# The route from the joint Q/V projection bank through the transpose to the V rows in stage A

A Trainium2 kernel in raw Bass, reviewed for correctness before it was run.

## The reference

~~~python
import numpy as np
import jax
import jax.numpy as jnp
def _softmax(x, axis=-1):
    return jax.nn.softmax(x, axis=axis)
def _gelu(x):
    return jax.nn.gelu(x, approximate=True)
def _silu(x):
    return jax.nn.silu(x)
def _sigmoid(x):
    return jax.nn.sigmoid(x)
def _layernorm(x, axis=-1, eps=1e-05):
    m = jnp.mean(x, axis=axis, keepdims=True)
    v = jnp.var(x, axis=axis, keepdims=True)
    return (x - m) / jnp.sqrt(v + eps)
def _scatter_add(tgt, idx, src, axis=0):
    return tgt.at[idx].add(src)
def _segment_sum(src, seg, n):
    return jax.ops.segment_sum(src, seg, n)
kernel_name = 'mk_seq_preln_d1_jaxref_r4_1eb070'
def setup_inputs(seed: int=0):
    np.random.seed(seed)
    _w = jnp.asarray
    def _L0_attn_setup():
        import jax, jax.numpy as jnp
        import numpy as np
        import math
        B, N, E, D = (4, 2048, 256, 64)
        key = jax.random.key(seed)
        kx, kq, kk, kv, ko = jax.random.split(key, 5)
        x = jax.random.normal(kx, (B, N, E), dtype=jnp.float32)
        wq = jnp.sign(jax.random.normal(kq, (D, E), dtype=jnp.float32)) / math.sqrt(E)
        wk = jnp.sign(jax.random.normal(kk, (D, E), dtype=jnp.float32)) / math.sqrt(E)
        wv = jnp.sign(jax.random.normal(kv, (D, E), dtype=jnp.float32)) / math.sqrt(E)
        wo = jnp.sign(jax.random.normal(ko, (E, D), dtype=jnp.float32)) / math.sqrt(D)
        return {'x': x, 'wq': wq, 'wk': wk, 'wv': wv, 'wo': wo}
    _L0_attn_in = _L0_attn_setup()
    def _L0_ffn_setup():
        import jax, jax.numpy as jnp
        import numpy as np
        from jax import lax
        H = 256
        E = 8
        E_MLP = E - 4
        TOP_K = 2
        I = 128
        KC = 4
        SHARED_SCALE = 1.0
        key = jax.random.key(seed)
        ks = jax.random.split(key, 8)
        B, S = (4, 1024)
        s_h = 1.0 / np.sqrt(H)
        s_i = 1.0 / np.sqrt(I)
        return {'hidden_states': jax.random.normal(ks[0], (B, S, H), dtype=jnp.float32), 'Wr': jax.random.normal(ks[1], (H, E), dtype=jnp.float32) * s_h, 'router_bias': jnp.zeros((E,), dtype=jnp.float32), 'Wg': jax.random.normal(ks[2], (E_MLP, H, I), dtype=jnp.float32) * s_h, 'Wu': jax.random.normal(ks[3], (E_MLP, H, I), dtype=jnp.float32) * s_h, 'Wd': jax.random.normal(ks[4], (E_MLP, I, H), dtype=jnp.float32) * s_i, 'conv_w': jax.random.normal(ks[5], (KC, 1, H), dtype=jnp.float32) * (1.0 / np.sqrt(KC)), 'conv_b': jnp.zeros((H,), dtype=jnp.float32)}
    _L0_ffn_in = _L0_ffn_setup()
    _d = {'L0_attn_x': _L0_attn_in['x'], 'L0_attn_wq': _L0_attn_in['wq'], 'L0_attn_wk': _L0_attn_in['wk'], 'L0_attn_wv': _L0_attn_in['wv'], 'L0_attn_wo': _L0_attn_in['wo'], 'L0_ffn_Wr': _L0_ffn_in['Wr'], 'L0_ffn_router_bias': _L0_ffn_in['router_bias'], 'L0_ffn_Wg': _L0_ffn_in['Wg'], 'L0_ffn_Wu': _L0_ffn_in['Wu'], 'L0_ffn_Wd': _L0_ffn_in['Wd'], 'L0_ffn_conv_w': _L0_ffn_in['conv_w'], 'L0_ffn_conv_b': _L0_ffn_in['conv_b']}
    _x0 = _d['L0_attn_x']
    _d['L0_attn_x'] = jax.random.normal(jax.random.fold_in(jax.random.key(seed), 1), (8, 2048, 256), dtype=_x0.dtype)
    del _x0
    return _d
def reference(L0_attn_x, L0_attn_wq, L0_attn_wk, L0_attn_wv, L0_attn_wo, L0_ffn_Wr, L0_ffn_router_bias, L0_ffn_Wg, L0_ffn_Wu, L0_ffn_Wd, L0_ffn_conv_w, L0_ffn_conv_b):
    def _L0_attn_ref(x, wq, wk, wv, wo):
        import jax, jax.numpy as jnp
        import numpy as np
        import math
        B, N, E, D = (4, 2048, 256, 64)
        Q = jnp.einsum('bne,de->bnd', x, wq)
        K = jnp.einsum('bne,de->bnd', x, wk)
        V = jnp.einsum('bne,de->bnd', x, wv)
        energy = jnp.einsum('bnd,bne->bde', K, V)
        context = jnp.einsum('bnd,bde->bne', Q, energy)
        context = context * jnp.asarray(math.sqrt(3.0 / D), dtype=context.dtype)
        out = jnp.einsum('bnd,ed->bne', context, wo)
        return out
    def _L0_ffn_ref(hidden_states, Wr, router_bias, Wg, Wu, Wd, conv_w, conv_b):
        import jax, jax.numpy as jnp
        import numpy as np
        from jax import lax
        H = 256
        E = 8
        E_MLP = E - 4
        TOP_K = 2
        I = 128
        KC = 4
        SHARED_SCALE = 1.0
        B, S, Hd = hidden_states.shape
        T = B * S
        x = hidden_states.reshape(T, Hd)
        scores = jax.nn.sigmoid(x @ Wr)
        _, idx = lax.top_k(scores + router_bias, TOP_K)
        w = jnp.take_along_axis(scores, idx, axis=-1)
        w = w / (jnp.sum(w, axis=-1, keepdims=True) + 1e-09)
        cw = jnp.zeros((T, E), dtype=x.dtype).at[jnp.arange(T)[:, None], idx].add(w)
        g = jnp.einsum('th,ehi->tei', x, Wg)
        u = jnp.einsum('th,ehi->tei', x, Wu)
        hid = jax.nn.silu(g) * u
        mlp_out = jnp.einsum('tei,eih->teh', hid, Wd)
        routed = jnp.einsum('te,teh->th', cw[:, :E_MLP], mlp_out)
        routed = routed + cw[:, E_MLP:E_MLP + 1] * x
        routed = routed + cw[:, E_MLP + 2:E_MLP + 3] * x
        routed = routed + cw[:, E_MLP + 3:E_MLP + 4] * jax.nn.relu(x)
        routed = routed.reshape(B, S, Hd)
        shared = lax.conv_general_dilated(hidden_states, conv_w, window_strides=(1,), padding=[(KC - 1, 0)], dimension_numbers=('NHC', 'HIO', 'NHC'), feature_group_count=Hd) + conv_b
        return routed + SHARED_SCALE * shared
    x = L0_attn_x
    x = x + _L0_attn_ref(_layernorm(x, axis=-1), L0_attn_wq, L0_attn_wk, L0_attn_wv, L0_attn_wo)
    x = x + _L0_ffn_ref(_layernorm(x, axis=-1), L0_ffn_Wr, L0_ffn_router_bias, L0_ffn_Wg, L0_ffn_Wu, L0_ffn_Wd, L0_ffn_conv_w, L0_ffn_conv_b)
    return x
_drawn_inputs = setup_inputs
def setup_inputs(seed=0):
    import zlib
    import numpy as np
    out = dict(_drawn_inputs(seed))
    spreads = {'L0_ffn_router_bias': (0.0, 0.8), 'L0_ffn_conv_b': (0.0, 0.8)}
    factors = {'L0_ffn_Wr': 8.0,
     'L0_ffn_Wg': 8.0,
     'L0_ffn_Wu': 8.0,
     'L0_ffn_Wd': 8.0,
     'L0_ffn_conv_w': 8.0}
    for name, (base, spread) in spreads.items():
        noise = np.random.default_rng([zlib.crc32(name.encode()), seed]).standard_normal(out[name].shape)
        drawn = base * np.exp(spread * noise) if base else spread * noise
        out[name] = jnp.asarray(drawn.astype(out[name].dtype))
    for name, factor in factors.items():
        out[name] = (out[name] * factor).astype(out[name].dtype)
    return out
~~~

## The kernel before

This version passed the check below.

Parts that the change does not touch are left out, as marked.

~~~python
import math
from contextlib import ExitStack
import concourse.bass as bass
from concourse import mybir
F32 = mybir.dt.float32
F32R = mybir.dt.float32r
U32 = mybir.dt.uint32
ALU = mybir.AluOpType
ACT = mybir.ActivationFunctionType
AXX = mybir.AxisListType.X
P = 128
LAG = {"I": -1, "L": 0, "A": 1, "X": 4, "B": 5, "R": 6, "C": 7, "Y": 8}
UNROLL = 4
EPS_LN = 1e-5
EPS_W = 1e-9
class Step:
    def __init__(self, r, s, groups):
        self.r, self.s, self.groups = r, s, groups
        self.peeled = isinstance(r, int)
    def on(self, stage):
        return not self.peeled or 0 <= UNROLL * self.r + self.s - LAG[stage] < self.groups
    def was_on(self, stage):
# ... lines 23 to 25 left out
    def first(self, stage):
        return (self.s - LAG[stage]) % UNROLL == 0
    def last(self, stage):
        return (self.s - LAG[stage]) % UNROLL == UNROLL - 1
    def group(self, stage):
# ... lines 31 to 46 left out
    def chain(self):
        return self.first("B") and self.on("B")
GU_BANK = [k % 3 for k in range(8)]
def program(nc, x, wq, wkT, wvT, woT, wr, rbias, wg, wu, wd, convwb, cw_rows, out):
    T, H = x.shape
    D = wq.shape[0]
    NE = wr.shape[1]
    EM, _, I = wg.shape
    KC = convwb.shape[1] - 1
    HC = H // P
    TG = 4
    GT = TG * P
    NG = T // GT
    SCALE = math.sqrt(3.0 / D)
    assert D == 64 and I == P and HC == 2 and NG % UNROLL == 0
    ROUNDS = (NG + max(LAG.values())) // UNROLL
    LOOP = (LAG["Y"] // UNROLL, NG // UNROLL)
    x_rows = x.rearrange("(n p) f -> p n f", p=P)
    out_rows = out.rearrange("(n p) f -> p n f", p=P)
    ctx = ExitStack()
    with ctx:
        def sb(name, shape, dt=F32):
            return ctx.enter_context(nc.sbuf_tensor(name, shape, dt))
        def bank(name):
            return ctx.enter_context(nc.psum_tensor(name, [P, 512], F32))
        def sem(name):
            return ctx.enter_context(nc.semaphore(name))
        wq_sb = sb("wq_sb", [D, H])
        wkT_sb = sb("wkT_sb", [P, HC, D])
        wqv = sb("wqv", [P, HC, 2 * D])
        woT_sb = sb("woT_sb", [D, H])
        wr_sb = sb("wr_sb", [P, HC, NE])
        wgu_hi = sb("wgu_hi", [P, 2, EM, HC, I], F32R)
        wgu_lo = sb("wgu_lo", [P, 2, EM, HC, I], F32R)
        wd_hi = sb("wd_hi", [P, EM, H], F32R)
        wd_lo = sb("wd_lo", [P, EM, H], F32R)
        conv_w = sb("conv_w", [P, HC, KC + 1])
        bias8 = sb("bias8", [P, NE])
        ident = sb("ident", [P, P])
        iota_u = sb("iota_u", [P, NE], U32)
        iota_f = sb("iota_f", [P, NE])
        eps_ln = sb("eps_ln", [P, TG])
        zero4 = sb("zero4", [P, TG])
        half_neg = sb("half_neg", [P, TG])
        inv_e = sb("inv_e", [P, TG * NE])
        xa = sb("xa", [P, 2, TG, H])
        stats1 = sb("stats1", [P, TG, 6])
        mv1 = sb("mv1", [P, TG, 2])
        negm1 = sb("negm1", [P, TG])
        rstd1 = sb("rstd1", [P, TG])
        shift1 = sb("shift1", [P, TG])
        xn = sb("xn", [P, 2, TG, H])
        xnT = sb("xnT", [P, HC, GT])
        q_hl = sb("q_hl", [P, 4, GT], F32R)
        vT = sb("vT", [P, GT])
        v_rows = sb("v_rows", [P, TG, D])
        p1 = sb("p1", [P, HC, D])
        et = sb("et", [D, 2, D])
        ff_hi = sb("ff_hi", [P, H], F32R)
        ff_lo = sb("ff_lo", [P, H], F32R)
        acc = sb("acc", [P, 4, TG, H])
        stats2 = sb("stats2", [P, TG, 6])
        mv2 = sb("mv2", [P, TG, 2])
        negm2 = sb("negm2", [P, TG])
        rstd2 = sb("rstd2", [P, TG])
        shift2 = sb("shift2", [P, TG])
        x2 = sb("x2", [P, 2, TG, H])
        PAD = KC - 1
        x2T = sb("x2T", [P, 2, HC, PAD + GT])
        x2T_hi = sb("x2T_hi", [P, 2, HC, GT], F32R)
        x2T_lo = sb("x2T_lo", [P, 2, HC, GT], F32R)
        logits = sb("logits", [P, TG * NE])
        enx = sb("enx", [P, TG * NE])
        den = sb("den", [P, TG * NE])
        score = sb("score", [P, TG, NE])
        biased = sb("biased", [P, TG, NE])
        top8 = sb("top8", [P, TG, 8])
        idx8 = sb("idx8", [P, TG, 8], U32)
        idxf = sb("idxf", [P, TG, 2])
        hot = sb("hot", [P, 2, TG, NE])
        chosen = sb("chosen", [P, TG, NE])
        raw = sb("raw", [P, TG, NE])
        wsum = sb("wsum", [P, TG])
        wsum_eps = sb("wsum_eps", [P, TG])
        winv = sb("winv", [P, TG])
        cw = sb("cw", [P, 2, NE, TG])
        coef = sb("coef", [P, 2, TG])
        cwT = sb("cwT", [EM * TG, P])
        cwb = sb("cwb", [P, 2, EM, GT])
        gate = sb("gate", [P, 2, GT])
        hid = sb("hid", [P, 2, GT])
        hid_hi = sb("hid_hi", [P, 2, GT], F32R)
        hid_lo = sb("hid_lo", [P, 2, GT], F32R)
        conv = sb("conv", [P, HC, GT])
        tick = sb("tick", [1, 1])
        w_stage = cwb[:, :, :, :].rearrange("p a e n -> p (a e n)")
        wg_st = w_stage[:, 0:EM * HC * I].rearrange("p (e c i) -> p e c i", e=EM, c=HC)
        wu_st = w_stage[:, EM * HC * I:2 * EM * HC * I].rearrange("p (e c i) -> p e c i", e=EM, c=HC)
        wd_st = w_stage[:, 2 * EM * HC * I:2 * EM * HC * I + EM * H].rearrange("p (e n) -> p e n", e=EM)
        ps_a = bank("ps_a")
        ps_gu = [bank(f"ps_gu{k}") for k in range(3)]
        ps_y = [bank(f"ps_y{h}") for h in range(2)]
        ps_sh = [bank(f"ps_sh{k}") for k in range(2)]
        w_loaded = sem("w_loaded")
        qv_loaded = sem("qv_loaded")
        xa_loaded = [sem(f"xa_loaded{k}") for k in range(2)]
        acc_loaded = [sem(f"acc_loaded{k}") for k in range(4)]
        out_stored = [sem(f"out_stored{k}") for k in range(4)]
        cw_stored = sem("cw_stored")
        cwb_loaded = [sem(f"cwb_loaded{k}") for k in range(2)]
        zeroed = sem("zeroed")
        ident_ready = sem("ident_ready")
        const_ready = sem("const_ready")
        iota_ready = sem("iota_ready")
        iotaf_ready = sem("iotaf_ready")
        whi_ready = sem("whi_ready")
        wlo_ready = sem("wlo_ready")
        stat1 = sem("stat1")
        aggr1 = sem("aggr1")
        veps1 = sem("veps1")
        rstd1_ready = sem("rstd1_ready")
        shift1_ready = sem("shift1_ready")
        xn_ready = sem("xn_ready")
        wqT_done = sem("wqT_done")
        wqT_out = sem("wqT_out")
        xnT_done = sem("xnT_done")
        xnT_ready = sem("xnT_ready")
        qv_done = sem("qv_done")
        qhi_ready = sem("qhi_ready")
        qlo_ready = sem("qlo_ready")
        vT_ready = sem("vT_ready")
        vrows_done = sem("vrows_done")
        vrows_ready = sem("vrows_ready")
        p1_done = sem("p1_done")
        p1_ready = sem("p1_ready")
        et_done, et_out = sem("et_done"), sem("et_out")
        f_done, fhi_out, flo_out = sem("f_done"), sem("fhi_out"), sem("flo_out")
        attn_done = sem("attn_done")
        x1_ready = sem("x1_ready")
        stat2 = sem("stat2")
        aggr2 = sem("aggr2")
        veps2 = sem("veps2")
        rstd2_ready = sem("rstd2_ready")
        shift2_ready = sem("shift2_ready")
        x2_ready = sem("x2_ready")
        x2T_done = sem("x2T_done")
        x2T_ready = sem("x2T_ready")
        x2Thi_ready = sem("x2Thi_ready")
        x2Tlo_ready = sem("x2Tlo_ready")
        halo_ready = sem("halo_ready")
        router_done = sem("router_done")
        logits_ready = sem("logits_ready")
        enx_ready = sem("enx_ready")
        rt = sem("rt")
        cw_ready = sem("cw_ready")
        cwT_done = sem("cwT_done")
        cwT_ready = sem("cwT_ready")
        gu_done = sem("gu_done")
        gate_ready = sem("gate_ready")
        gatew_ready = sem("gatew_ready")
        hid_ready = sem("hid_ready")
        hidhi_ready = sem("hidhi_ready")
        hidlo_ready = [sem(f"hidlo_ready{k}") for k in range(2)]
        down_done = sem("down_done")
        tap_ready = sem("tap_ready")
        conv_ready = sem("conv_ready")
        ident_added = sem("ident_added")
        relu_ready = sem("relu_ready")
        relu_added = sem("relu_added")
        conv_moved = sem("conv_moved")
        y_done = sem("y_done")
        out_ready = sem("out_ready")
        CT = HC * PAD
        N_LOADS = 5 + 2 * EM + 1
        NSPLIT = 3
        def steps(eng, body, stop=LOOP[1]):
            for r in range(LOOP[0]):
                for s in range(UNROLL):
                    body(Step(r, s, NG))
            with eng.Fori(LOOP[0], stop, 1) as r:
                for s in range(UNROLL):
                    body(Step(r, s, NG))
            for r in range(stop, ROUNDS):
                for s in range(UNROLL):
                    body(Step(r, s, NG))
        block = ctx.enter_context(nc.Block())
        @block.sync
        def _(sp):
# ... lines 235 to 282 left out
            sp.wait_ge(cw_stored, 16 * NG)
        @block.tensor
        def _(pe):
            def three(dst, a_hi, a_lo, b_hi, b_lo, start, stop):
                nc.tensor.matmul(dst, a_hi, b_hi, start=start, stop=False, skip_group_check=True)
                nc.tensor.matmul(dst, a_hi, b_lo, start=False, stop=False, skip_group_check=True)
                return nc.tensor.matmul(dst, a_lo, b_hi, start=False, stop=stop, skip_group_check=True)
            def gate_up(st, k):
                e, w = divmod(k, 2)
# ... lines 292 to 301 left out
                for c in range(HC):
                    last = three(ps_gu[GU_BANK[k]][:, :], wgu_hi[:, w, e, c], wgu_lo[:, w, e, c],
                                 x2T_hi[:, q, c], x2T_lo[:, q, c], c == 0, c == HC - 1)
                last.then_inc(gu_done, 1)
            def down(st, stage, e):
                pe.wait_ge(hidlo_ready[e % 2], st.before(stage, EM // 2, e // 2 + 1))
                q = e % 2
                for h in range(2):
                    for k in range(2):
                        tok = slice((2 * h + k) * P, (2 * h + k + 1) * P)
                        last = three(ps_y[h][:, k * H:(k + 1) * H], hid_hi[:, q, tok], hid_lo[:, q, tok],
                                     wd_hi[:, e], wd_lo[:, e], False, e == EM - 1)
                    if h == 0 and e == EM - 1:
                        last.then_inc(y_done, 1)
                last.then_inc(down_done, 1)
            def conv_transpose(st):
                pe.wait_ge(conv_ready, st.before("C", CT, CT))
                if st.later("C", 1):
                    pe.wait_ge(out_ready, st.before("C", 2))
                for h in range(2):
                    for k in range(2):
                        t = 2 * h + k
                        for c in range(HC):
                            at = k * H + c * P
                            last = nc.tensor.matmul(ps_y[h][:, at:at + P], conv[:, c, t * P:(t + 1) * P],
                                                    ident[:, :], is_transpose=True, start=(at == 0), stop=False,
                                                    skip_group_check=True)
                last.then_inc(conv_moved, 1)
            def early(st):
                return not st.on("R") and not st.on("B")
            def wq_transpose():
                pe.wait_ge(qv_loaded, 32)
                for c in range(HC):
                    last = nc.tensor.transpose(ps_sh[1][:, c * D:(c + 1) * D], wq_sb[:, c * P:(c + 1) * P],
                                               ident[0:D, 0:D])
                last.then_inc(wqT_done, 1)
            def xn_transpose(st, c):
                if c == 0:
                    pe.wait_ge(xn_ready, st.before("A", TG, TG))
                b = ps_sh[c] if early(st) else ps_a
                if early(st):
                    if st.later("A", 1):
                        pe.wait_ge(xnT_ready, st.before("A", HC, c + 1 - HC))
                    elif c == 1:
                        pe.wait_ge(wqT_out, 1)
                elif c == 1:
                    pe.wait_ge(xnT_ready, st.before("A", HC, 1))
                elif st.on("R"):
                    pe.wait_ge(logits_ready, st.before("R", 1, 1))
                else:
                    pe.wait_ge(flo_out, st.chains(1, 1))
                if c == 0 and st.later("A", 1):
                    pe.wait_ge(p1_ready, st.before("A"))
                for t in range(TG):
                    last = nc.tensor.transpose(b[:, t * P:(t + 1) * P],
                                               xn[:, st.slot("A", 2), t, c * P:(c + 1) * P], ident[:, :])
                last.then_inc(xnT_done, 1)
            def qv_project(st):
                pe.wait_ge(wqT_out, 1)
                for c in range(HC):
                    pe.wait_ge(xnT_ready, st.before("A", HC, HC if c or not early(st) else 1))
                    if c == 0 and early(st) and st.later("A", 1):
                        pe.wait_ge(p1_ready, st.before("A"))
                    last = nc.tensor.matmul(ps_a[:, :], wqv[:, c], xnT[:, c], start=(c == 0), stop=(c == HC - 1))
                last.then_inc(qv_done, 1)
            def v_transpose(st):
                pe.wait_ge(qlo_ready, st.before("A", 1, 1))
                pe.wait_ge(vT_ready, st.before("A", 1, 1))
                for t in range(TG):
                    last = nc.tensor.transpose(ps_a[:, t * D:(t + 1) * D], vT[D:P, t * P:(t + 1) * P],
                                               ident[D:P, D:P])
                last.then_inc(vrows_done, 1)
            def p1_partial(st):
                pe.wait_ge(vrows_ready, st.before("A", 1, 1))
                q = st.slot("A", 2)
                for c in range(HC):
                    for t in range(TG):
                        last = nc.tensor.matmul(ps_a[:, c * D:(c + 1) * D], xn[:, q, t, c * P:(c + 1) * P],
                                                v_rows[:, t], start=(t == 0), stop=(t == TG - 1))
                last.then_inc(p1_done, 1)
            def x2_transpose(st, c):
                if c == 1 and st.later("R", 1):
                    pe.wait_ge(cwT_ready, st.before("R"))
                for t in range(TG):
                    if c == 0:
                        pe.wait_ge(x2_ready, st.before("R", TG, t + 1))
                    last = nc.tensor.transpose(ps_sh[c][:, t * P:(t + 1) * P],
                                               x2[:, st.slot("R", 2), t, c * P:(c + 1) * P], ident[:, :])
                last.then_inc(x2T_done, 1)
            def router(st):
                pe.wait_ge(x2T_ready, st.before("R", HC, HC))
                if st.chain():
                    pe.wait_ge(flo_out, st.chains(1, 1))
                else:
                    pe.wait_ge(p1_ready, st.before("A"))
                b, q = ps_a, st.slot("R", 2)
                for t in range(TG):
                    for c in range(HC):
                        last = nc.tensor.matmul(b[:, t * NE:(t + 1) * NE],
                                                x2T[:, q, c, PAD + t * P:PAD + (t + 1) * P], wr_sb[:, c],
                                                start=(c == 0), stop=(c == HC - 1))
                last.then_inc(router_done, 1)
            def attention(st, h):
                if h == 0 and st.chain():
                    pe.wait_ge(flo_out, st.chains(1, 1))
                if h == 0 and st.on("R"):
                    pe.wait_ge(x2Tlo_ready, st.before("R", HC, HC))
                b, q = ps_sh[1 - h], st.slot("B", 4)
                for k in range(2):
                    tok = slice((2 * h + k) * P, (2 * h + k + 1) * P)
                    at = slice(k * H, (k + 1) * H)
                    nc.tensor.matmul(b[:, at], q_hl[:, q, tok], ff_hi[:, :], start=True, stop=False,
                                     skip_group_check=True)
                    last = nc.tensor.matmul(b[:, at], q_hl[:, q, tok], ff_lo[:, :], start=False, stop=True,
                                            skip_group_check=True)
                last.then_inc(attn_done, 1)
            def weights_transpose(st):
                pe.wait_ge(cw_ready, st.before("R", 1, 1))
                if st.on("B"):
                    pe.wait_ge(x1_ready, st.before("B", 2, 1))
                else:
                    pe.wait_ge(x2Tlo_ready, st.before("R", HC, HC))
                nc.tensor.transpose(ps_sh[1][0:EM * TG, 0:P],
                                    cw[:, st.slot("R", 2), 0:EM].rearrange("p e t -> p (e t)"), ident[:, :])\
                    .then_inc(cwT_done, 1)
            def chain_et(st):
                pe.wait_ge(p1_ready, st.before("B", 1, TG))
                for c in range(HC):
                    last = nc.tensor.matmul(ps_a[0:D, 0:D], p1[:, c], wkT_sb[:, c], start=(c == 0),
                                            stop=(c == HC - 1))
                last.then_inc(et_done, 1)
            def chain_f(st):
                pe.wait_ge(et_out, st.chains(2, 2))
                nc.tensor.matmul(ps_a[:, 0:H], et[:, :, :].rearrange("v a k -> v (a k)"), woT_sb[:, :],
                                 start=True, stop=True).then_inc(f_done, 1)
            pe.wait_ge(ident_ready, 1)
            wq_transpose()
            def body(st):
                c_on, y_on, r_on, a_on, b_on, m_on = (st.on("C"), st.on("Y"), st.on("R"), st.on("A"), st.on("B"),
                                                      st.chain())
                if st.peeled and b_on and st.before("B") == 0:
                    pe.wait_ge(w_loaded, 16 * N_LOADS)
                if st.peeled and c_on and st.before("C") == 0:
                    pe.wait_ge(wlo_ready, NSPLIT)
                if c_on:
                    gate_up(st, 0)
                    gate_up(st, 1)
                if m_on:
                    chain_et(st)
                if r_on:
                    x2_transpose(st, 0)
                if y_on:
                    down(st, "Y", EM - 1)
                if r_on:
                    x2_transpose(st, 1)
                if m_on:
                    chain_f(st)
                if c_on:
                    gate_up(st, 2)
                if r_on:
                    router(st)
                if a_on:
                    xn_transpose(st, 0)
                if c_on:
                    gate_up(st, 3)
                if b_on:
                    attention(st, 0)
                if a_on:
                    xn_transpose(st, 1)
                if c_on:
                    gate_up(st, 4)
                    conv_transpose(st)
                    down(st, "C", 0)
                if b_on:
                    attention(st, 1)
                if a_on:
                    qv_project(st)
                if c_on:
                    gate_up(st, 5)
                    gate_up(st, 6)
                if a_on:
                    v_transpose(st)
                if c_on:
                    down(st, "C", 1)
                if a_on:
                    p1_partial(st)
                if r_on:
                    weights_transpose(st)
                if c_on:
                    gate_up(st, 7)
                    down(st, "C", 2)
            steps(pe, body)
        @block.scalar
        def _(act):
            def copy(dst, src, scale=1.0):
                return nc.scalar.activation(dst, src, ACT.Copy, scale=scale)
            def silu(st, e):
                act.wait_ge(gu_done, st.before("C", 2 * EM, 2 * e + 1))
                if st.later("C", 1) or e > 1:
                    act.wait_ge(hid_ready, st.before("C", EM, e - 1))
                nc.scalar.activation(gate[:, e % 2], ps_gu[GU_BANK[2 * e]][:, :], ACT.Silu)\
                    .then_inc(gate_ready, 1)
            def hid_high(st, e):
                act.wait_ge(hid_ready, st.before("C", EM, e + 1))
                if st.later("C", 1) or e > 1:
                    act.wait_ge(down_done, st.before("C", EM, e - 1))
                copy(hid_hi[:, e % 2], hid[:, e % 2]).then_inc(hidhi_ready, 1)
            def x2T_out(st, c):
                act.wait_ge(x2T_done, st.before("R", HC, c + 1))
                q = st.slot("R", 2)
                if c == 0:
                    if st.later("R", 1):
                        act.wait_ge(halo_ready, st.before("R"))
                    if st.later("R", 2):
                        act.wait_ge(conv_ready, st.before("R", CT, -CT))
                        act.wait_ge(gu_done, st.before("R", 2 * EM, -2 * EM))
                copy(x2T[:, q, c, PAD:PAD + GT], ps_sh[c][:, :]).then_inc(x2T_ready, 1)
                copy(x2T_hi[:, q, c], ps_sh[c][:, :]).then_inc(x2Thi_ready, 1)
            def chain_copy(st, done, count, pairs, out_sem, scale=1.0):
                act.wait_ge(done, count)
                for dst, src in pairs:
                    copy(dst, src, scale).then_inc(out_sem, 1)
            def split_weights():
                act.wait_ge(w_loaded, 16 * N_LOADS)
                copy(wgu_hi[:, 0].rearrange("p e c i -> p (e c i)"), wg_st.rearrange("p e c i -> p (e c i)"))\
                    .then_inc(whi_ready, 1)
                copy(wgu_hi[:, 1].rearrange("p e c i -> p (e c i)"), wu_st.rearrange("p e c i -> p (e c i)"))\
                    .then_inc(whi_ready, 1)
                copy(wd_hi[:, :, :], wd_st).then_inc(whi_ready, 1)
            def wqT_copy():
                act.wait_ge(wqT_done, 1)
                copy(wqv[:, :, 0:D], ps_sh[1][:, 0:HC * D].rearrange("p (c d) -> p c d", c=HC)).then_inc(wqT_out, 1)
            def xnT_out(st, c):
                act.wait_ge(xnT_done, st.before("A", HC, c + 1))
                if c == 0 and st.later("A", 1):
                    act.wait_ge(qv_done, st.before("A"))
                b = ps_sh[c] if not st.on("R") and not st.on("B") else ps_a
                copy(xnT[:, c], b[:, :]).then_inc(xnT_ready, 1)
            def q_high(st):
                act.wait_ge(qv_done, st.before("A", 1, 1))
                k = st.slot("A", 4)
                if st.later("A", 4):
                    act.wait_ge(attn_done, st.before("A", 2, -6))
                copy(q_hl[0:D, k], ps_a[0:D, :]).then_inc(qhi_ready, 1)
            def v_high(st):
                if st.later("A", 1):
                    act.wait_ge(vrows_done, st.before("A"))
                copy(vT[D:P, :], ps_a[D:P, :]).then_inc(vT_ready, 1)
            def v_rows_out(st):
                act.wait_ge(vrows_done, st.before("A", 1, 1))
                if st.later("A", 1):
                    act.wait_ge(p1_done, st.before("A"))
                copy(v_rows[:, :, :], ps_a[:, 0:TG * D].rearrange("p (t d) -> p t d", t=TG)).then_inc(vrows_ready, 1)
            def norm1(st):
                q = st.slot("L", 2)
                act.wait_ge(shift1_ready, st.before("L", 1, 1))
                if st.later("L", 2):
                    act.wait_ge(p1_done, st.before("L", 1, -1))
                for t in range(TG):
                    nc.scalar.activation(xn[:, q, t], xa[:, q, t], ACT.Identity, bias=shift1[:, t:t + 1],
                                         scale=rstd1[:, t:t + 1]).then_inc(xn_ready, 1)
            def norm2(st):
                q = st.slot("B", 2)
                act.wait_ge(shift2_ready, st.before("B", 1, 1))
                if st.later("B", 2):
                    act.wait_ge(relu_added, st.before("B", 1, -1))
                    act.wait_ge(x2T_done, st.before("B", HC, -HC))
                for t in range(TG):
                    nc.scalar.activation(x2[:, q, t], acc[:, st.slot("B", 4), t], ACT.Identity,
                                         bias=shift2[:, t:t + 1], scale=rstd2[:, t:t + 1]).then_inc(x2_ready, 1)
            def body(st):
                c_on, r_on, m_on = st.on("C"), st.on("R"), st.chain()
                if st.peeled and st.group("L") == LAG["B"] - 1:
                    split_weights()
                if c_on:
                    silu(st, 0)
                if m_on:
                    chain_copy(st, et_done, st.chains(1, 1), [(et[:, 0], ps_a[0:D, 0:D]), (et[:, 1], ps_a[0:D, 0:D])],
                               et_out, SCALE)
                if r_on:
                    x2T_out(st, 0)
                    x2T_out(st, 1)
                if m_on:
                    chain_copy(st, f_done, st.chains(1, 1), [(ff_hi[:, :], ps_a[:, 0:H])], fhi_out)
                if c_on:
                    silu(st, 1)
                    hid_high(st, 0)
                if r_on:
                    act.wait_ge(router_done, st.before("R", 1, 1))
                    if st.later("R", 1):
                        act.wait_ge(enx_ready, st.before("R"))
                    copy(logits[:, :], ps_a[:, 0:TG * NE]).then_inc(logits_ready, 1)
                if st.on("A"):
                    xnT_out(st, 0)
                    xnT_out(st, 1)
                if c_on:
                    silu(st, 2)
                    q = st.slot("C", 2)
                    for t in range(TG):
                        act.wait_ge(ident_added, st.before("C", TG, t + 1))
                        nc.scalar.activation(x2[:, q, t], x2[:, q, t], ACT.Relu, scale=cw[:, q, EM + 3, t:t + 1])\
                            .then_inc(relu_ready, 1)
                    hid_high(st, 1)
                if st.on("A"):
                    q_high(st)
                    v_high(st)
                if r_on:
                    q = st.slot("R", 2)
                    act.wait_ge(x2T_ready, st.before("R", HC, HC))
                    if st.later("R", 1):
                        act.wait_ge(conv_moved, st.before("R"))
                    for c in range(HC):
                        nc.scalar.activation(conv[:, c], x2T[:, q, c, PAD:PAD + GT], ACT.Identity,
                                             bias=conv_w[:, c, KC:KC + 1], scale=conv_w[:, c, PAD:PAD + 1])\
                            .then_inc(tap_ready, 1)
                if c_on:
                    silu(st, 3)
                    hid_high(st, 2)
                if st.on("A"):
                    v_rows_out(st)
                if st.on("L"):
                    norm1(st)
                if r_on:
                    act.wait_ge(cwT_done, st.before("R", 1, 1))
                    if st.later("R", 1):
                        act.wait_ge(cw_stored, st.before("R", 16))
                    copy(cwT[:, :], ps_sh[1][0:EM * TG, 0:P]).then_inc(cwT_ready, 1)
                if c_on:
                    hid_high(st, 3)
                if st.on("B"):
                    norm2(st)
            wqT_copy()
            steps(act, body)
        @block.vector
        def _(dve):
            v = nc.vector
            def turn(sem, count):
                dve.wait_ge(sem, count)
                v.tensor_copy(tick[:, :], iota_f[0:1, 0:1])
            def hidden(st, e):
                dve.wait_ge(gatew_ready, st.before("C", EM, e + 1))
                dve.wait_ge(gu_done, st.before("C", 2 * EM, 2 * e + 2))
                if st.later("C", 1) or e > 1:
                    dve.wait_ge(hidlo_ready[e % 2], st.before("C", EM // 2, e // 2))
                v.tensor_tensor(hid[:, e % 2], ps_gu[GU_BANK[2 * e + 1]][:, :], gate[:, e % 2], ALU.mult)\
                    .then_inc(hid_ready, 1)
            def hid_low(st, e):
                dve.wait_ge(hidhi_ready, st.before("C", EM, e + 1))
                v.tensor_tensor(hid_lo[:, 0], hid[:, 0], hid_hi[:, 0].bitcast(F32), ALU.subtract)\
                    .then_inc(hidlo_ready[0], 1)
            def conv_tap(st, n):
                q, k = st.slot("C", 2), PAD - 1 - n
                for c in range(HC):
                    if n == 0:
                        dve.wait_ge(tap_ready, st.before("C", HC, c + 1))
                    else:
                        dve.wait_ge(conv_ready, st.before("C", CT, HC * (n - 1) + c + 1))
                    v.scalar_tensor_tensor(conv[:, c], x2T[:, q, c, k:k + GT], conv_w[:, c, k:k + 1],
                                           conv[:, c], ALU.mult, ALU.add).then_inc(conv_ready, 1)
            def norm1_stats(st):
# ... lines 662 to 686 left out
            RT = 12 + 2 * TG
# ... lines 688 to 740 left out
            def f_low(st):
                dve.wait_ge(fhi_out, st.chains(1, 1))
                v.tensor_tensor(ff_lo[:, :], ps_a[:, 0:H], ff_hi[:, :].bitcast(F32), ALU.subtract).then_inc(flo_out, 1)
            def q_low(st):
                k = st.slot("A", 4)
                dve.wait_ge(qhi_ready, st.before("A", 1, 1))
                v.tensor_tensor(q_hl[D:P, k], ps_a[0:D, :], q_hl[0:D, k].bitcast(F32), ALU.subtract)\
                    .then_inc(qlo_ready, 1)
            def p1_add(st):
                dve.wait_ge(p1_done, st.before("A", 1, 1))
                now = ps_a[:, 0:HC * D].rearrange("p (c d) -> p c d", c=HC)
                if st.first("A"):
                    if st.later("A", 1):
# ... lines 754 to 778 left out
            def body(st):
# ... lines 780 to 782 left out
                if r_on:
# ... lines 784 to 790 left out
                    else:
                        v.tensor_copy(x2T[:, q, :, 0:PAD], x2T[:, 1 - q, :, GT:GT + PAD]).then_inc(halo_ready, 1)
                if c_on:
                    dve.wait_ge(halo_ready, st.before("C", 1, 1))
# ... lines 795 to 846 left out
        def _(pool):
            g = nc.gpsimd
            g.memset(ident[:, :], 0.0).then_inc(zeroed, 1)
            pool.wait_ge(zeroed, 1)
            g.affine_select(out=ident[:, :], in_=ident[:, :], compare_op=ALU.not_equal, fill=1.0, base=0,
                            pattern=[[-1, P]], channel_multiplier=1).then_inc(ident_ready, 1)
            g.iota(iota_u[:, :], pattern=[[1, NE]], base=0, channel_multiplier=0).then_inc(iota_ready, 1)
# ... lines 854 to 905 left out
def kernel(**inputs):
# ... lines 907 to 911 left out
    B, N, H = a["attn_x"].shape
    KC = a["ffn_conv_w"].shape[0]
    EM = a["ffn_Wg"].shape[0]
# ... lines 915 to 928 left out
    for name, v in laid_out.items():
        v = np.ascontiguousarray(v)
        arrays[f"in_{name}"] = v
        args.append(nc.dram_tensor(f"in_{name}", v.shape, mybir.dt.from_np(v.dtype), kind="ExternalInput").ap())
    group = 4 * P
    args.append(nc.dram_tensor("cw_rows", (B * N // group, EM, group), F32, kind="Internal").ap())
    args.append(nc.dram_tensor("out_0", (B * N, H), F32, kind="ExternalOutput").ap())
# ... lines 936 to 939 left out
~~~

## The change

After the joint projection, the bank `ps_a` holds Q in partitions 0 to 63 and V in partitions 64 to 127. The new version evacuates the whole bank to `qvT` in one copy. It transposes four full 128 by 128 blocks with the full identity instead of four half-height V blocks at a partition offset. `v_rows_out` then picks the V half of each transposed block, and the rest of the attention path stays as it was.

~~~diff
--- before.py
+++ after.py
@@ -97,9 +97,9 @@
         shift1 = sb("shift1", [P, TG])
         xn = sb("xn", [P, 2, TG, H])
         xnT = sb("xnT", [P, HC, GT])
         q_hl = sb("q_hl", [P, 4, GT], F32R)
-        vT = sb("vT", [P, GT])
+        qvT = sb("qvT", [P, GT])
         v_rows = sb("v_rows", [P, TG, D])
         p1 = sb("p1", [P, HC, D])
         et = sb("et", [D, 2, D])
         ff_hi = sb("ff_hi", [P, H], F32R)
@@ -173,9 +173,9 @@
         xnT_ready = sem("xnT_ready")
         qv_done = sem("qv_done")
         qhi_ready = sem("qhi_ready")
         qlo_ready = sem("qlo_ready")
-        vT_ready = sem("vT_ready")
+        qvT_ready = sem("qvT_ready")
         vrows_done = sem("vrows_done")
         vrows_ready = sem("vrows_ready")
         p1_done = sem("p1_done")
         p1_ready = sem("p1_ready")
@@ -363,14 +363,13 @@
                     if c == 0 and early(st) and st.later("A", 1):
                         pe.wait_ge(p1_ready, st.before("A"))
                     last = nc.tensor.matmul(ps_a[:, :], wqv[:, c], xnT[:, c], start=(c == 0), stop=(c == HC - 1))
                 last.then_inc(qv_done, 1)
-            def v_transpose(st):
+            def qv_transpose(st):
                 pe.wait_ge(qlo_ready, st.before("A", 1, 1))
-                pe.wait_ge(vT_ready, st.before("A", 1, 1))
-                for t in range(TG):
-                    last = nc.tensor.transpose(ps_a[:, t * D:(t + 1) * D], vT[D:P, t * P:(t + 1) * P],
-                                               ident[D:P, D:P])
+                pe.wait_ge(qvT_ready, st.before("A", 1, 1))
+                for t in range(TG):
+                    last = nc.tensor.transpose(ps_a[:, t * P:(t + 1) * P], qvT[:, t * P:(t + 1) * P], ident[:, :])
                 last.then_inc(vrows_done, 1)
             def p1_partial(st):
                 pe.wait_ge(vrows_ready, st.before("A", 1, 1))
                 q = st.slot("A", 2)
@@ -479,9 +478,9 @@
                 if c_on:
                     gate_up(st, 5)
                     gate_up(st, 6)
                 if a_on:
-                    v_transpose(st)
+                    qv_transpose(st)
                 if c_on:
                     down(st, "C", 1)
                 if a_on:
                     p1_partial(st)
@@ -542,17 +541,17 @@
                 k = st.slot("A", 4)
                 if st.later("A", 4):
                     act.wait_ge(attn_done, st.before("A", 2, -6))
                 copy(q_hl[0:D, k], ps_a[0:D, :]).then_inc(qhi_ready, 1)
-            def v_high(st):
+            def qv_out(st):
                 if st.later("A", 1):
                     act.wait_ge(vrows_done, st.before("A"))
-                copy(vT[D:P, :], ps_a[D:P, :]).then_inc(vT_ready, 1)
+                copy(qvT[:, :], ps_a[:, :]).then_inc(qvT_ready, 1)
             def v_rows_out(st):
                 act.wait_ge(vrows_done, st.before("A", 1, 1))
                 if st.later("A", 1):
                     act.wait_ge(p1_done, st.before("A"))
-                copy(v_rows[:, :, :], ps_a[:, 0:TG * D].rearrange("p (t d) -> p t d", t=TG)).then_inc(vrows_ready, 1)
+                copy(v_rows[:, :, :], ps_a[:, :].rearrange("p (t d) -> p t d", t=TG)[:, :, D:P]).then_inc(vrows_ready, 1)
             def norm1(st):
                 q = st.slot("L", 2)
                 act.wait_ge(shift1_ready, st.before("L", 1, 1))
                 if st.later("L", 2):
@@ -603,9 +602,9 @@
                             .then_inc(relu_ready, 1)
                     hid_high(st, 1)
                 if st.on("A"):
                     q_high(st)
-                    v_high(st)
+                    qv_out(st)
                 if r_on:
                     q = st.slot("R", 2)
                     act.wait_ge(x2T_ready, st.before("R", HC, HC))
                     if st.later("R", 1):
~~~

## The check

The check is the build for the chip, then a run in the instruction-level simulator with its race detector on. The run must end, and the outputs must be finite and agree with the reference within bounds. The ways it can end:

A. it passes
B. a data race: two accesses to the same memory (SBUF, PSUM or DRAM) that nothing orders, a PSUM bank conflict among them
C. a semaphore race: a wait that different increments can meet, or an increment or clear that is not ordered with a wait and can change what the wait sees
D. deadlock or hang: instructions wait on each other for ever, whether the build finds the cycle, the simulator stops, or the run times out
E. NaN or inf turns up in an output or on the way
F. wrong values: finite, but they differ from the reference by more than the check allows
G. a read of memory that was never written or still holds another tile's data, or an access out of bounds
H. the build refuses the kernel: no space, an operand or instruction that the hardware rules do not allow, or a check of the builder such as low-precision accumulation
I. the chip stops the program with an error

## The review, before the run

**Layout and values.**
- `wqv[:, :, 0:D]` is filled by `wqT_copy`, so projection rows 0 to 63 are Q and rows 64 to 127 are the V half.
- After `transpose(ps_a[:, t * P:(t + 1) * P], qvT[:, t * P:(t + 1) * P], ident[:, :])`, columns 64 to 127 of block t hold V for that token tile.
- `rearrange("p (t d) -> p t d", t=TG)[:, :, D:P]` has shape [128, 4, 64], which matches `v_rows`.
- Four blocks of 128 fp32 columns fill exactly one 2 KiB bank. `xn_transpose` already uses this form.
- `qvT` is fully written before it is read, so no unwritten half reaches the array. Its size equals that of `vT`.

**SBUF reuse.**
- `qvT` is rewritten only after `act.wait_ge(vrows_done, st.before("A"))`, so the previous trip's transposes have finished.
- `v_rows` is rewritten only after `p1_done` of the previous trip. Both waits are unchanged.

**Semaphore counts.**
- `qvT_ready` rises once per A trip and is waited for with `st.before("A", 1, 1)`.
- `vrows_done` and `vrows_ready` also rise once per trip. No wait is added or removed, so no new cycle appears.

**TensorE writes to `ps_a`.**
- The transposes now overwrite 512 columns instead of 256.
- They wait for `qlo_ready` and `qvT_ready`. ACT runs `q_high` before `qv_out` in order, so all three readers of the projection are done.
- `p1_partial` waits for `vrows_ready`, so it cannot overwrite the strided V read.
- Each `start=(t == 0)` group in `p1_partial` completes before the next opens, as before.

**Readers of the projection in `ps_a`.** This place deserves the least trust. Three instructions read the bank between `qv_done` and the transposes:
- ACT `q_high` reads `ps_a[0:D, :]` and raises `qhi_ready`.
- DVE `q_low` waits only for `qhi_ready`, then reads `ps_a[0:D, :]` again for the subtraction.
- ACT `qv_out`, the next ACT instruction in `body`, used to read `ps_a[D:P, :]` and now reads `ps_a[:, :]`.

`qhi_ready` releases `q_low` at the moment ACT moves on to `qv_out`. Neither waits for the other: `q_low` has no wait on `qvT_ready`, and `qv_out` has none on `qlo_ready`. PE waits for both, but that orders only the transposes.

In the old version the two ran side by side on quadrants 2–3 (ACT) and 0–1 (DVE) of one bank. Now both touch quadrants 0 and 1, each over 512 columns.

The Trainium skill's page "PSUM — Partial Sum Buffer" says that two engines on the same bank and the same 32-partition quadrant collide, with reads against reads included. It adds that different quadrants of one bank are safe. The old half-bank copy met that rule and the new full-bank copy does not.

An accidental ordering elsewhere could hide this if something in front of `q_low` in the DVE stream waits for a later ACT instruction. In the first A step (step 1, group 0), R, B and C are all off. ACT goes straight from `q_high` to `qv_out`, and in that step it has no stage R, B or C instruction after `qv_out` for which DVE could wait in front of `q_low`. Part of the DVE body is left out. However, the rename touches no DVE line, so DVE never waited for `vT_ready`. There are 16384 / 512 = 32 A trips, and each has the same unordered pair.

No values change in a plain functional sense, because both are reads. A failure therefore depends on the race detector treating a same-bank, same-quadrant pair on two engines as a conflict. A cure would make `qv_out` wait for `qlo_ready`, or make `q_low` wait for `qvT_ready` and read Q from `qvT`.

**Build.** The operands are full-partition fp32 and legal. Slicing a rearranged access pattern is already done with `w_stage`.

Chances: A 17%, B 75%, C 1%, D 1%, E 1%, F 2%, G 1%, H 1%, I 1%.

Forecast: B.

## The result

The version failed with a data race.

~~~text
PsumBankConflict: PSUM bank conflict (core 0): DVE READ(ps_a) and the earlier Activation READ(ps_a) both use PSUM bank 0, partitions 0-31, and nothing orders them: the earlier instruction is Activation instruction #9 and engine DVE is only synchronized with Activation instructions through #8. Two engines may not access one 2048-byte PSUM bank within the same 32-partition quadrant at the same time, reads included and whether or not their bytes overlap (here partitions 0-127 on Activation and 0-63 on DVE): the bank is one single-ported RAM per partition and the hardware does not arbitrate. On trn2 the NEFF runs to completion and NRT reports TRAINIUM_NC_ERROR_TYPE_PSUM_COLLISION (NRT_EXEC_COMPLETED_WITH_ERR, code 1004), a colliding read can return corrupted data and a colliding Activation or DVE write is mostly dropped; measured for every pairing of a PE write, an Activation read or write and a DVE read or write in one block, clean across quadrants and across banks. Order the two with a semaphore wait, or put them on different banks. (neuron-cc's scheduler fences such pairs, in a pass concourse does not run; Tile serializes the accesses to each PSUM bank.)
Prior Instruction I-2847 : ACT Activation out=[dt.float32@qvT_set:[[512, 128], [1, 512]]] in=[dt.float32@ps_a_set:[[512, 128], [1, 512]], 0, 1, 0] func=ActivationFunctionType.Copy  update:S[qvT_ready]++1
Current Instruction I-3948 : DVE TensorTensor wait:S[qhi_ready]>=1 out=[dt.float32r@q_hl_set+131072:[[2048, 64], [1, 512]]] in=[dt.float32@ps_a_set:[[512, 64], [1, 512]], dt.float32@q_hl_set:[[2048, 64], [1, 512]]] op=AluOpType.subtract  update:S[qlo_ready]++1
~~~

## The repair

A later version passed the same check. Against the failing version:

~~~diff
--- before.py
+++ after.py
@@ -737,18 +737,19 @@
                 dve.wait_ge(x2Thi_ready, st.before("R", HC, c + 1))
                 v.tensor_tensor(x2T_lo[:, q, c], ps_sh[c][:, :], x2T_hi[:, q, c].bitcast(F32), ALU.subtract)\
                     .then_inc(x2Tlo_ready, 1)
             def f_low(st):
                 dve.wait_ge(fhi_out, st.chains(1, 1))
                 v.tensor_tensor(ff_lo[:, :], ps_a[:, 0:H], ff_hi[:, :].bitcast(F32), ALU.subtract).then_inc(flo_out, 1)
             def q_low(st):
                 k = st.slot("A", 4)
                 dve.wait_ge(qhi_ready, st.before("A", 1, 1))
+                dve.wait_ge(qvT_ready, st.before("A", 1, 1))
                 v.tensor_tensor(q_hl[D:P, k], ps_a[0:D, :], q_hl[0:D, k].bitcast(F32), ALU.subtract)\
                     .then_inc(qlo_ready, 1)
             def p1_add(st):
                 dve.wait_ge(p1_done, st.before("A", 1, 1))
                 now = ps_a[:, 0:HC * D].rearrange("p (c d) -> p c d", c=HC)
                 if st.first("A"):
                     if st.later("A", 1):
                         dve.wait_ge(et_done, st.chains())
                     v.tensor_copy(p1[:, :, :], now).then_inc(p1_ready, 1)
~~~

## Why

**The fault.** After the projection raises `qv_done`, three instructions read bank `ps_a` before the transposes overwrite it.

- ACT runs `copy(q_hl[0:D, k], ps_a[0:D, :]).then_inc(qhi_ready, 1)` in `q_high`.
- The next ACT instruction is now `copy(qvT[:, :], ps_a[:, :]).then_inc(qvT_ready, 1)` in `qv_out`.
- DVE runs `q_low`, which waits only with `dve.wait_ge(qhi_ready, st.before("A", 1, 1))` and then reads `ps_a[0:D, :]`.

`qhi_ready` orders `q_low` behind `q_high`. It says nothing about `qv_out`, which ACT issues after `q_high`. PE waits for both `qlo_ready` and `qvT_ready` in `qv_transpose`, but that orders the transposes behind the two readers and not the readers against each other.

The old `v_high` had the same missing order, yet it read `ps_a[D:P, :]`, partitions 64 to 127. `q_low` read partitions 0 to 63, so the two engines were in different quadrants and the earlier version passed. Widening the copy to all 128 partitions puts ACT into quadrants 0 and 1 beside DVE.

**The message.** The instruction numbers can be counted out if they run from 1 and count ACT's activations.

- `wqT_copy` is #1.
- In step 0 only stage L is on for ACT, and `norm1` issues four activations, #2 to #5.
- In step 1 stage A is on for group 0. `xnT_out` issues #6 and #7, `q_high` is #8 and `qv_out` is #9.

This fits "engine DVE is only synchronized with Activation instructions through #8" and "the earlier instruction is Activation instruction #9". The DVE side fits too. It waits for `S[qhi_ready]>=1`, and its output offset 131072 is 64 partitions of 2048 elements, which is slot 0 of `q_hl[D:P, k]`. The conflict is therefore reported on the first A trip. Neither instruction has a wait on the other in any of the 32 A trips. Whether some other wait orders the pair in a later trip, where stage C adds ACT work after `qv_out`, cannot be read from the printed code, because the order of the DVE body is left out.

**The repair.** The only changed line is `dve.wait_ge(qvT_ready, st.before("A", 1, 1))`, placed in `q_low` before the subtraction. `qvT_ready` rises when `qv_out` completes, once per A trip, and PE already used the same count. DVE therefore reads the bank after ACT's full copy of the same trip has ended. This is a true ordering of the two reads and not a way of hiding them from the checker.

It adds no cycle. `qv_out` directly follows `q_high`, for which `q_low` already waited, and its own wait is for the previous trip's `vrows_done`, which does not depend on this trip's `q_low`.

The price is that `q_low` can no longer run beside ACT's copy to `qvT`. The PE wait for `qvT_ready` is now implied by `qlo_ready`, because `q_low` cannot finish before `qv_out`; it does no harm.

**What has nothing to do with it.** The buffer `qvT` (the same size as `vT`), the full-identity transposes over 512 columns and the strided read `[:, :, D:P]` in `v_rows_out` stay as they were in the version that passes. The repaired run shows that their layout and values are right.

**What is not settled.** Other cures were not run: making `qv_out` wait for `qlo_ready`, or reading Q from `qvT` in `q_low`. Going back to the half-bank copy with the half-height transposes is the earlier version, which passed. No run shows how long the two reads overlap in time.

## On a chip

Yes, where the two reads overlap in time: the Trainium skill's page "PSUM — Partial Sum Buffer" reports that a ScalarE read and a VectorE read of one bank and quadrant raise `PSUM_COLLISION` (status 1004) and mostly return wrong data, and the tool message names the same error and says that a colliding read can return corrupted data. By the code, a damaged read in `q_low` would spoil the low half of Q that attention multiplies, while damaged Q rows of `qvT` would be dropped by `[:, :, D:P]`. That the reads overlap in this kernel on a chip was not run, but `qhi_ready` can release `q_low` just as ACT goes on to `qv_out`.

## The review in hindsight

The review was right in both letter and cause. The deciding step was to list every reader of `ps_a` between `qv_done` and the transposes, and then to ask which semaphore orders `q_low` against `qv_out`. It found that "Neither waits for the other" and compared the quadrants before and after the change.

It also narrowed the ways in which an accident could have hidden the fault. In step 1, group 0, stages R, B and C are off, so ACT has no stage R, B or C instruction after `qv_out` for which DVE could wait in front of `q_low`. The tool's #8 and #9 match that place. Its claim that each of the 32 trips has the same unordered pair goes further than the printed code, which leaves out the order of the DVE body. For the part of the DVE body that is left out, it reasoned that the rename touches no DVE line, so DVE never waited for `vT_ready`.

One of its two proposed cures began with the wait that the repair adds, `qvT_ready` in `q_low`. The repair kept the read from `ps_a`, so also reading Q from `qvT` was not needed.

One sentence is too narrow: "A failure therefore depends on the race detector treating a same-bank, same-quadrant pair on two engines as a conflict." That holds for this check, but the PSUM page the review names also reports wrong data from colliding reads on the chip.

## What to carry to other kernels

When a change widens the partition range of a PSUM access, recheck every other engine's access to that bank by 32-partition quadrant, reads included. Two unordered readers on two engines that were safe only because they stood in different quadrants become a conflict once they share one, although no data dependence has changed. A semaphore raised by one instruction does not cover the next instruction of the same engine, and a third engine that waits for both readers does not order them against each other.
